# A change to a kernel

A Trainium2 kernel in raw Bass. Each change is traced through the code before it is run; then its result is given, and at the end why.

## The inputs

From the reference program:

~~~python
kernel_name = 'mk_adaln_d2_jaxref_r8_20d611'
~~~

The reference program's inputs, by name, type and shape:

~~~text
L0_attn_x: float32 [8, 256, 256]
L0_attn_Wq: float32 [256, 256]
L0_attn_Wk: float32 [256, 64]
L0_attn_Wv: float32 [256, 64]
L0_attn_Wo: float32 [256, 256]
L0_ffn_W1: float32 [1024, 256]
L0_ffn_W2: float32 [256, 1024]
L0_ffn_W3: float32 [1024, 256]
L0_c: float32 [8, 256]
L0_wmod: float32 [256, 1536]
L1_attn_Wq: float32 [256, 2048]
L1_attn_bq: float32 [2048]
L1_attn_Wk: float32 [256, 128]
L1_attn_bk: float32 [128]
L1_attn_Wv: float32 [256, 128]
L1_attn_bv: float32 [128]
L1_attn_Wo: float32 [2048, 256]
L1_attn_bo: float32 [256]
L1_ffn_gate_w: float32 [16, 256]
L1_ffn_w13: float32 [16, 352, 256]
L1_ffn_w2: float32 [16, 256, 176]
L1_ffn_sw13: float32 [704, 256]
L1_ffn_sw2: float32 [256, 352]
L1_c: float32 [8, 256]
L1_wmod: float32 [256, 1536]
~~~

## The kernel

This version passes the check below. Parts that the changes do not touch are left out, as marked.

~~~python
from contextlib import ExitStack
import concourse.bass as bass
from concourse import mybir
import numpy as np
F32 = mybir.dt.float32
F32R = mybir.dt.float32r
BF16 = mybir.dt.bfloat16
ALU = mybir.AluOpType
ACT = mybir.ActivationFunctionType
AX = mybir.AxisListType
P = 128
NB = 8
T = 256
D = 256
KC = D // P
# ... lines 16 to 19 left out
HID = 1024
HT = HID // P
# ... lines 22 to 25 left out
MOE = EXP * INNER + SHARED
MT = (MOE + P - 1) // P
# ... lines 28 to 69 left out
def expert_rows():
    s = np.zeros((3 * NC, MT * P), np.uint16)
# ... lines 72 to 80 left out
def wait(eng, sem, b, per, n):
    v = b * per + n
    if isinstance(v, int) and v <= 0:
        return
    eng.wait_ge(sem, v)
def stand(eng, turns):
    eng.sem_inc(turns, 1)
class Steps:
    def __init__(self, sem, per):
        self.sem, self.per, self.b, self.n = sem, per, 0, 0
    def start(self, b):
        assert self.n in (0, self.per), (self.sem.name if hasattr(self.sem, "name") else "", self.n, self.per)
        self.b, self.n = b, 0
    def __call__(self, eng, ins, hold=True):
        ins.then_inc(self.sem, 1)
        self.n += 1
        if hold:
            eng.wait_ge(self.sem, self.b * self.per + self.n)
def adaln_two_layers(nc, x, consts, selrows, cT, wmod, wq, wk, wv, wo, w13, w2, wk1, wv1, bcol1, wo1, bo1,
                     gate, moe, gate_rows, out):
    ctx = ExitStack()
    with ctx:
        def sb(name, shape, dt=F32):
            return ctx.enter_context(nc.sbuf_tensor(name, shape, dt))
        def sem(name):
            return ctx.enter_context(nc.semaphore(name))
        XA = sb("residual", [P, NB * TT, D])
# ... lines 108 to 115 left out
        CT = sb("cond_T", [P, 2, KC, NB])
        CS = sb("cond_silu", [P, 2, KC, NB])
        MODC = sb("mod_cols", [P, 2, NB, 8])
# ... lines 119 to 126 left out
        XN = [sb("xn_attn", [P, TT, D]), sb("xn_ffn", [P, TT, D])]
        HTT = [sb("hT_attn", [P, KC, T]), sb("hT_ffn", [P, KC, T])]
        HFH = sb("hT_ffn_high", [P, KC, T], F32R)
        HFL = sb("hT_ffn_low", [P, KC, T], F32R)
        TH = [sb("tanh0", [P, T]), sb("tanh1", [P, T])]
        AG = [sb("act0", [P, T]), sb("act1", [P, T])]
        HB = [sb("hid0", [P, T]), sb("hid1", [P, T])]
        HH = [sb("hid_high0", [P, T], F32R), sb("hid_high1", [P, T], F32R)]
# ... lines 135 to 145 left out
        W2RAW = SETUP[:, 6144:8192].rearrange("p (a d) -> p a d", a=HT)
        W2PING = SETUP[:, 8192:10240].rearrange("p (a d) -> p a d", a=HT)
# ... lines 148 to 165 left out
        W2HI = s0("w2_hadamard_high", [P, HT, D], F32R)
        W2LO = s0("w2_hadamard_low", [P, HT, D], F32R)
# ... lines 168 to 178 left out
        MODR = PR[0][0:NB, :]
        GR = PR[1][0:NB, 0:2 * D].rearrange("b (s d) -> b s d", s=2)
        GT = PR[1][0:NB, 2 * D:4 * D].rearrange("b (s d) -> b s d", s=2)
# ... lines 182 to 187 left out
        LATE = MT - EARLY
# ... lines 189 to 192 left out
        SELC = sb("sel_expert", [3 * NC, MT * P], BF16)
# ... lines 194 to 196 left out
        PT1 = HTT[0]
        P1 = XN[0]
# ... lines 199 to 212 left out
        def moe_tile(j, k, h, rows):
            hi, lo, n = (WHI_A, WLO_A, j) if j < EARLY else (WHI_B, WLO_B, j - EARLY)
            at = (2 * h + k) * P
            return hi[:, n, at:at + rows], lo[:, n, at:at + rows]
# ... lines 217 to 219 left out
        PS = ctx.enter_context(nc.psum_tensor("psum", [P, 8, 512], F32))
# ... lines 221 to 223 left out
        OP = PS[:, 4, :]
        GUP = [PS[:, 5, :], PS[:, 6, :]]
        FO = PS[:, 7, :]
        CTX = [OP, ring[3]]
        CB = OP
        GUP1 = [PS[:, 5, :], PS[:, 6, :], PS[:, 3, :]]
        def bank1(j):
            last = MT - 1
            if j == last:
                return GUP1[1], j - 2
            return GUP1[j % 3], (j - 3 if j >= 3 else {0: last - 3, 1: last, 2: last - 1}[j] - MT)
        (ld_x, ld_consts, ld_w0, ld_w13, ld_w2, ld_mod, ld_wo1, ld_l1, ld_early, ld_sel) = (
            sem(n) for n in ("ld_x", "ld_constants", "ld_attn0", "ld_w13", "ld_w2raw", "ld_mod", "ld_wo1raw",
                             "ld_attn1", "ld_moe_early", "ld_sel"))
        ld_late = [sem(f"ld_moe_late{i}") for i in range(len(LOTS) - 1)]
        gates_stored, out_stored = sem("gates_stored"), sem("out_stored")
        dve_setup, pool_setup, act_setup = sem("dve_setup"), sem("pool_setup"), sem("act_setup")
        (cs_ready, mod_ps, mod_sb, modT_ps, modc_ready, gr_ready, w2_ps, w2_ping, w2_done, w2_split, w13_split,
         wo1_done, consts_ready, late_high, late_done, early_done) = (sem(n) for n in (
            "cond_ready", "mod_in_psum", "mod_in_sbuf", "modT_in_psum", "mod_cols_ready", "gate_rows_ready",
            "w2_in_psum", "w2_evacuated", "w2_ready", "w2_split", "w13_split", "wo1_ready", "consts_ready",
            "late_high", "late_done", "early_done"))
        def names(layer, which):
            return {n: sem(f"{n}_{layer}{which}") for n in (
                "gate_in", "mv", "rstd", "xn", "xnT", "hT", "hT_split", "x_done")}
        L = [dict(attn=names(0, "a"), ffn=names(0, "f")), dict(attn=names(1, "a"), ffn=names(1, "f"))]
        s = {n: sem(n) for n in (
            "q_ps", "k_ps", "v_ps", "rope_done", "qk_split", "v_done", "kst_ps", "kst_done", "qst_ps",
# ... lines 252 to 265 stand in the diff
            if isinstance(b, int):
                return XA[:, b * TT + tt, :]
            return XA[:, bass.ds(b * TT + tt, 1), :].rearrange("p a d -> p (a d)")
        def xboth(b):
            return XA[:, b * TT:(b + 1) * TT, :] if isinstance(b, int) else XA[:, bass.ds(b * TT, TT), :]
        def layer0_turns(eng, turn):
            turn(0, None, 1)
            turn(1, 0, 2)
            with eng.Fori(2, NB - 1) as i:
                turn(i, i - 1, i + 1)
            turn(NB - 1, NB - 2, None)
            turn(None, NB - 1, None)
        def layer1_turns(eng, turn):
            turn(0, None, None)
            turn(1, 0, None)
            with eng.Fori(2, NB) as i:
                turn(i, i - 1, i - 2)
            turn(None, NB - 1, NB - 2)
# ... lines 284 to 294 left out
        def _(sp):
# ... lines 296 to 307 left out
            sp.dma_start(XA[:, TT:NB * TT, :], x[T:NB * T, :].rearrange("(n p) d -> p n d", p=P)).then_inc(ld_x, 16)
# ... lines 309 to 323 left out
            def gate_row(layer, side, b):
                n = L[layer]["attn" if side == 0 else "ffn"]
                wait(sp, n["x_done"], b, 1, 0)
                src = gate_rows[layer, b:b + 1, side, :] if isinstance(b, int) else \
                    gate_rows[layer, bass.ds(b, 1), side, :]
# ... lines 329 to 341 left out
            def turn1(ia, jf, prev):
                if ia is not None:
                    gate_row(1, 0, ia)
                if prev is not None:
                    store(prev)
                if jf is not None:
                    gate_row(1, 1, jf)
            def store(b):
                wait(sp, L[1]["ffn"]["x_done"], b, 1, 1)
# ... lines 351 to 353 left out
            sp.wait_ge(L[0]["attn"]["x_done"], NB)
            sp.wait_ge(L[0]["ffn"]["x_done"], NB)
# ... lines 356 to 361 left out
            store(NB - 1)
            sp.wait_ge(out_stored, 16 * NB)
        @block.gpsimd
        def _(po):
            n_ = [0]
            def step(ins):
                n_[0] += 1
                ins.then_inc(pool_setup, 1)
                po.wait_ge(pool_setup, n_[0])
            step(po.memset(HALF[:, :], -0.5))
            norm_steps = {(l, w): Steps(ch[f"pool_{l}{w[0]}"], 1) for l in (0, 1) for w in ("attn", "ffn")}
            def norm(layer, which, b):
                side = 0 if which == "attn" else 1
                m = L[layer][which]
                st = norm_steps[layer, which]
                st.start(b)
                wait(po, m["mv"], b, 1, 1)
                wait(po, m["xn"], b, 1, 0)
# ... lines 380 to 400 stand in the diff
                while h > 1:
                    step(po.tensor_tensor(WO1RAW[:, 0:h, :], WO1RAW[:, 0:h, :], WO1RAW[:, h:2 * h, :], ALU.add))
                    h //= 2
                po.tensor_tensor(WO1[:, :], WO1RAW[:, 0, :], WO1RAW[:, 1, :], ALU.add).then_inc(wo1_done, 1)
                po.wait_ge(w2_done, 1)
                step(po.tensor_copy(W2HI[:, :, :], W2F[:, :, :]))
                po.tensor_tensor(W2LO[:, :, :], W2F[:, :, :], W2HI[:, :, :].bitcast(F32), ALU.subtract)\
                    .then_inc(w2_split, 1)
                po.wait_ge(ld_w13, 16)
                step(po.tensor_copy(W13H[:, :, :, :], W13RAW[:, :, :, :]))
                po.tensor_tensor(W13L[:, :, :, :], W13RAW[:, :, :, :], W13H[:, :, :, :].bitcast(F32), ALU.subtract)\
                    .then_inc(w13_split, 1)
            def early(b):
                hi, raw, lo = (w[:, b, :] if isinstance(b, int) else
                               w[:, bass.ds(b, 1), :].rearrange("p a n -> p (a n)") for w in (WHI_A, RAW_A, WLO_A))
                if isinstance(b, int) and b == 0:
                    po.wait_ge(ld_early, 16)
                po.tensor_copy(hi, raw).then_inc(early_done, 1)
                wait(po, early_done, b, 2, 1)
                stand(po, turns["pool"])
                po.tensor_tensor(lo, raw, hi.bitcast(F32), ALU.subtract).then_inc(early_done, 1)
# ... lines 422 to 432 stand in the diff
                        setup_splits()
                    for j in range(1, 6):
                        tile(j)
                    for g in range(KV):
                        wait(po, s["exp_done"], ia, 2 * KV, 2 * g + 2)
                        stand(po, turns["pool"])
                        pa = PR[g % 2][:, 0:4 * T].rearrange("p (r t) -> p r t", r=REP)[:, :, 0:P]
                        pb = PR[g % 2][:, 4 * T:6 * T].rearrange("p (r t) -> p r t", r=REP)
                        for pr in (pa, pb):
                            po.affine_select(out=pr, in_=pr, compare_op=ALU.is_ge, fill=0.0, base=0,
                                             pattern=[[0, REP], [1, P]], channel_multiplier=-1).then_inc(s["masked"], 1)
                        if g == 3:
                            tile(6)
                    if nxt is not None:
                        norm(0, "attn", nxt)
                    tile(7)
                    early(ia)
                else:
                    for j in range(1, HT):
                        tile(j)
            norm(0, "attn", 0)
# ... lines 454 to 465 stand in the diff
                        norm(1, "ffn", ia)
                    n = late_at(ia, jf, j)
                    if n is not None:
                        po.wait_ge(late_high, n + 1)
                        po.tensor_tensor(WLO_B[:, n, :], RAW_B[:, n, :], WHI_B[:, n, :].bitcast(F32), ALU.subtract)\
                            .then_inc(late_done, 1)
            layer1_turns(po, turn1)
        @block.scalar
        def _(act):
            act.wait_ge(ld_mod, 32)
            nc.scalar.activation(CS[:, :, :, :], CT[:, :, :, :], ACT.Tanh, scale=0.5).then_inc(act_setup, 1)
            act.wait_ge(w2_ps, 1)
            nc.scalar.activation(W2PING.rearrange("p a d -> p (a d)"), PS[:, 4:8, :].rearrange("p b n -> p (b n)"),
                                 ACT.Copy, scale=1.0 / 64).then_inc(w2_ping, 1)
            def split_hT(layer, b):
                m = L[layer]["ffn"]
                wait(act, m["hT"], b, 1, 1)
                nc.scalar.activation(HFH[:, :, :], HTT[1][:, :, :], ACT.Copy).then_inc(m["hT_split"], 1)
            def tanh0(b, j):
# ... lines 485 to 494 stand in the diff
                                         ACT.Copy).then_inc(s["qst_act"], 1)
                if ia is not None:
                    b = ia
                    if isinstance(b, int) and b == 0:
                        act.wait_ge(gates_stored, 32)
                        act.wait_ge(consts_ready, 1)
                    wait(act, s["v_ps"], b, 1, 1)
                    wait(act, s["pv_ps"], b, KV, 0)
                    nc.scalar.activation(VA[:, :, :, 0:DH], ring[3][:, 0:2 * 64].rearrange("p (t g d) -> p t g d", t=TT, g=KV),
                                         ACT.Copy).then_inc(s["v_done"], 1)
                if jf is not None:
                    split_hT(0, jf)
                tile(0)
                if ia is not None:
# ... lines 509 to 518 left out
                    nc.scalar.activation(NMT[:, :], ring[3][0:64, 0:T], ACT.Copy).then_inc(s["nmT_done"], 1)
# ... lines 520 to 529 left out
                    tile(7)
                    wait(act, s["ctxT_ps"], b, 1, 1)
                    nc.scalar.activation(CXT.rearrange("p k t -> p (k t)"), ring[0], ACT.Copy)\
                        .then_inc(s["ctxT_done"], 1)
                else:
                    for j in range(1, HT):
                        tile(j)
            layer0_turns(act, turn0)
# ... lines 538 to 544 stand in the diff
                    wait(act, s["kv1_ps"], b, 1, 1)
                    nc.scalar.activation(KT1, ring[1][:, 0:T], ACT.Identity, bias=BC1[:, 0:1]).then_inc(s["kv1_done"], 1)
                    nc.scalar.activation(VT1, ring[1][:, T:2 * T], ACT.Identity, bias=BC1[:, 1:2]).then_inc(s["kv1_done"], 1)
                if what == "scores":
                    wait(act, s["v1T_ps"], b, 1, 1)
                    nc.scalar.activation(V1.rearrange("p i d -> p (i d)"), ring[2][:, 0:T], ACT.Copy).then_inc(s["v1_done"], 1)
                if what == "softmax":
                    wait(act, s["nmb1"], b, 1, 1)
# ... lines 553 to 555 left out
                if what == "probsT":
                    wait(act, s["pT1_ps"], b, 1, 1)
                    nc.scalar.activation(PT1[:, :, :].rearrange("p i t -> p (i t)"), ring[2], ACT.Copy).then_inc(s["pT1_done"], 1)
                if what == "ctx":
                    wait(act, s["o1_ps"], b, 1, 1)
                    nc.scalar.activation(OT1, ring[1][:, 0:T], ACT.Copy).then_inc(s["o1_done"], 1)
# ... lines 562 to 566 left out
            def turn1(ia, jf, prev):
                if jf is not None:
                    if prev is not None:
                        wait(act, s["gu1_ps"], prev, MT, MT)
                    split_hT(1, jf)
                    wait(act, s["cT_ps"], jf, 1, 1)
                    if prev is not None:
                        wait(act, s["cb_ps"], prev, MT, MT)
                    nc.scalar.activation(CTT[:, :], ring[0].bitcast(BF16)[0:3 * NC, 0:T], ACT.Copy).then_inc(s["cT_done"], 1)
                    tanh1(jf, 0)
# ... lines 577 to 588 stand in the diff
            n_ = [0]
            def step(ins):
                n_[0] += 1
                ins.then_inc(dve_setup, 1)
                dve.wait_ge(dve_setup, n_[0])
            dve.wait_ge(ld_consts, 48)
            dve.tensor_copy(SELQ[:, :, :, :], SELQK[:, 0:S_K - S_Q].rearrange("p (r h n) -> p r h n", r=REP, h=2))
            dve.tensor_copy(SELK[:, :, :, :], SELQK[:, S_K - S_Q:S_ALL - S_Q].rearrange("p (c h n) -> p c h n", c=2, h=2))
# ... lines 597 to 601 left out
            step(dve.scalar_tensor_tensor(CS[:, :, :, :].rearrange("p l k b -> p (l k b)"),
                                          CS[:, :, :, :].rearrange("p l k b -> p (l k b)"), 1.0,
                                          CT[:, :, :, :].rearrange("p l k b -> p (l k b)"), ALU.add, ALU.mult))
            dve.tensor_scalar(CS[:, :, :, :], CS[:, :, :, :], 0.5, None, ALU.mult).then_inc(cs_ready, 1)
            norm_steps = {(l, w): Steps(ch[f"dve_n{l}{w[0]}"], 1) for l in (0, 1) for w in ("attn", "ffn")}
            def norm(layer, which, b):
                side = 0 if which == "attn" else 1
                m = L[layer][which]
                st = norm_steps[layer, which]
                st.start(b)
                if which == "ffn":
                    wait(dve, L[layer]["attn"]["x_done"], b, 1, 1)
                elif layer == 1:
                    wait(dve, L[0]["ffn"]["x_done"], b, 1, 1)
                stand(dve, turns["dve"])
                for tt in range(TT):
                    ins = dve.bn_stats(ST[side][:, tt, :], xtile(b, tt))
                st(dve, ins)
                stand(dve, turns["dve"])
                dve.bn_aggr(MV[side][:, 0, :], ST[side][:, 0, :])
                dve.bn_aggr(MV[side][:, 1, :], ST[side][:, 1, :]).then_inc(m["mv"], 1)
                wait(dve, m["mv"], b, 1, 1)
                wait(dve, m["rstd"], b, 1, 1)
                wait(dve, m["xnT"], b, 1, 0)
                for tt in range(TT):
# ... lines 627 to 632 stand in the diff
                mc = MODC[:, layer, b:b + 1, 4 * side:4 * side + 4] if isinstance(b, int) else \
                    MODC[:, layer, bass.ds(b, 1), 4 * side:4 * side + 4]
                dve.tensor_copy(MB_[side][:, :], mc.rearrange("p a c -> p (a c)")).then_inc(mod_cols_in[layer][side], 1)
                wait(dve, mod_cols_in[layer][side], b, 1, 1)
                wait(dve, m["xnT"], b, 1, 1)
                if which == "ffn":
                    wait(dve, m["hT_split"], b, 2, 0)
                for k in range(KC):
                    ins = dve.tensor_scalar(HTT[side][:, k, :], bank[:, k * T:(k + 1) * T], MB_[side][:, 2 + k:3 + k],
                                            MB_[side][:, k:k + 1], ALU.mult, ALU.add)
                ins.then_inc(m["hT"], 1)
            def residual(layer, which, b, ps, Y, st, filled, per, read, bias=None):
                m = L[layer][which]
                g = spread(GB_[0 if which == "attn" else 1][:, :].rearrange("p (a d) -> p a d", a=1), 1, TT)
                wait(dve, s[filled], b, per, per)
                wait(dve, m["gate_in"], b, 16, 16)
                src = ps.rearrange("p (t d) -> p t d", t=TT)
                if bias is not None:
                    dve.tensor_tensor(Y, src, spread(bias[:, :].rearrange("p (a d) -> p a d", a=1), 1, TT),
                                      ALU.add).then_inc(s[read], 1)
                    wait(dve, s[read], b, 1, 1)
                    st(dve, dve.tensor_tensor(Y, Y, g, ALU.mult))
                else:
                    dve.tensor_tensor(Y, src, g, ALU.mult).then_inc(s[read], 1)
                    wait(dve, s[read], b, 1, 1)
                dve.tensor_tensor(xboth(b), xboth(b), Y, ALU.add).then_inc(m["x_done"], 1)
            dve.wait_ge(ld_x, 16)
            norm(0, "attn", 0)
            for l in range(2):
                for c in range(3):
# ... lines 663 to 665 left out
                    dve.tensor_copy(MODR[:, c * 512:(c + 1) * 512], ring[c][0:NB, :]).then_inc(mod_sb, 1)
# ... lines 667 to 670 left out
                for a in range(2):
                    dve.tensor_copy(mc[:, a, 0, :, :], mt[:, a, 0, :, :])
                    ins = dve.tensor_scalar(mc[:, a, 1, :, :], mt[:, a, 1, :, :], 1.0, None, ALU.add)
                ins.then_inc(modc_ready, 1)
                g = MODR[:, :].rearrange("p (a c d) -> p a c d", a=2, c=3)[:, :, 2, :]
                step(dve.scalar_tensor_tensor(GT[:, :, :], g, -1.0, g, ALU.mult, ALU.max))
# ... lines 677 to 679 left out
                step(dve.tensor_scalar(GR[:, :, :], g, 0.0, 2.0, ALU.is_ge, ALU.mult))
                step(dve.tensor_scalar(GR[:, :, :], GR[:, :, :], -1.0, None, ALU.add))
                dve.tensor_tensor(GR[:, :, :], GR[:, :, :], GT[:, :, :], ALU.mult).then_inc(gr_ready, 1)
            dve.wait_ge(w2_ping, 1)
            for h, src, dst in ((1, W2PING, W2RAW), (2, W2RAW, W2PING), (4, W2PING, W2F[:, :, :])):
                v = src.rearrange("p (n s h) d -> p n s (h d)", s=2, h=h)
                o = dst.rearrange("p (n s h) d -> p n s (h d)", s=2, h=h)
                dve.tensor_tensor(o[:, :, 0, :], v[:, :, 0, :], v[:, :, 1, :], ALU.add)
                ins = dve.tensor_tensor(o[:, :, 1, :], v[:, :, 0, :], v[:, :, 1, :], ALU.subtract)
# ... lines 689 to 692 left out
            a0 = Steps(ch["dve_a0"], 6 + 1 + 4)
            f0 = Steps(ch["dve_f0"], HT)
            def rope(b, c):
# ... lines 696 to 701 left out
                dve.tensor_tensor(RT[0:rows, 0, :], ps[:, 0:T], cosT[0:rows, :], ALU.mult)
                dve.tensor_tensor(RT[0:rows, 1, :], ps[:, T:2 * T], sinT[0:rows, :], ALU.mult).then_inc(s["rope_done"], 1)
                wait(dve, s["rope_done"], b, 3, {0: 1, 2: 2, 1: 3}[c])
                a0(dve, dve.tensor_tensor(QR[0:rows, c, :], RT[0:rows, 0, :], RT[0:rows, 1, :], ALU.add))
                a0(dve, dve.tensor_copy(QH[0:rows, c, :], QR[0:rows, c, :]))
                dve.tensor_tensor(QL[0:rows, c, :], QR[0:rows, c, :], QH[0:rows, c, :].bitcast(F32),
                                  ALU.subtract).then_inc(s["qk_split"], 1)
            def hidden0(b, j):
                wait(dve, s["tanh0"], b, HT, j + 1)
                wait(dve, s["low0"], b, HT, j - 1)
                f0(dve, dve.scalar_tensor_tensor(AG[j % 2][:, :], TH[j % 2][:, :], 1.0, GUP[j % 2][:, 0:T],
                                                 ALU.add, ALU.mult))
                dve.tensor_tensor(HB[j % 2][:, :], AG[j % 2][:, :], GUP[j % 2][:, T:2 * T], ALU.mult).then_inc(s["hid0"], 1)
            def turn0(ia, jf, nxt):
# ... lines 716 to 718 left out
                def evac_qst(m, bank):
                    wait(dve, s["qst_ps"], ia, 4, m + 1)
                    dve.tensor_copy(QST[:, m // 2, 2:4, :].rearrange("p r t -> p (r t)"), ring[bank]).then_inc(s["qst_dve"], 1)
                if jf is not None:
                    f0.start(jf)
                    norm(0, "ffn", jf)
                if ia is not None:
                    b = ia
                    a0.start(b)
                    rope(b, 0)
# ... lines 729 to 734 stand in the diff
                    evac_qst(1, 1)
                    tile(1)
                    evac_qst(3, 2)
                    for g in range(KV):
                        c, gg = g // 4, g % 4
                        wait(dve, s["s_ps"], b, 2 * KV, 2 * g + 1)
                        dve.tensor_reduce(NM[:, 0, c, gg, :], SPB.rearrange("p (r t) -> p r t", r=REP), AX.X, ALU.max,
                                          negate=True).then_inc(s["max_done"], 1)
# ... lines 743 to 753 left out
                    for c in range(2):
                        ins = dve.tensor_tensor(NMS[:, :, :, 1, c, :], NM[:, :, c, :, :], NMS[:, :, :, 0, c, :].bitcast(F32),
                                                ALU.subtract)
# ... lines 757 to 771 left out
                    for n in range(4):
# ... lines 773 to 777 left out
                        for g in range(4):
                            ins = dve.tensor_tensor(
                                CX[:, tt, (4 * q + g) * 32:(4 * q + g + 1) * 32].rearrange("p (r d) -> p r d", r=REP),
                                v[:, g, :, 0:DH],
                                spread(rd[:, g, :].rearrange("p (r o) -> p r o", o=1), 2, DH), ALU.mult)
                        ins.then_inc(s["ctx_done"], 1)
                    if nxt is not None:
                        modulate(0, "attn", nxt, ring[3])
                    residual(0, "attn", b, ring[1], RT[:, :, :], a0, "wo_ps", 1, "wo_read")
                else:
                    for j in range(HT):
                        tile(j)
                if jf is not None:
                    residual(0, "ffn", jf, FO, XN[1][:, :, :], f0, "down0_used", HT, "ffn0_read")
            modulate(0, "attn", 0, ring[3])
# ... lines 793 to 809 stand in the diff
                dve.tensor_reduce(LMX[:, :], ring[2][:, 0:TT * EXP].rearrange("p (t e) -> p t e", t=TT), AX.X, ALU.max,
                                  negate=True).then_inc(s["lmax"], 1)
                wait(dve, s["lexp"], b, TT, TT)
                st(dve, dve.reciprocal(RZ[:, :], ZZ[:, :]))
                for tt in range(TT):
                    ins = dve.tensor_scalar(S18[:, tt, 0:EXP], SE[:, tt, :], RZ[:, tt:tt + 1], None, ALU.mult)
                st(dve, ins)
                stand(dve, turns["dve"])
                for tt in range(TT):
                    ins = dve.max(M8[:, tt, :], S18[:, tt, 0:EXP])
                st(dve, ins)
                st(dve, dve.memset(M8[:, :, TOPK:8], -1.0))
                stand(dve, turns["dve"])
                for tt in range(TT):
                    ins = dve.match_replace(RP[:, tt, :], M8[:, tt, :], S18[:, tt, :], 0.0)
                st(dve, ins)
                st(dve, dve.tensor_tensor(CW[:, :, 0:EXP], S18[:, :, 0:EXP], RP[:, :, 0:EXP], ALU.subtract))
                st(dve, dve.tensor_reduce(WS[:, :], CW[:, :, 0:EXP], AX.X, ALU.add))
                st(dve, dve.tensor_scalar(WS[:, :], WS[:, :], 1e-20, None, ALU.add))
                st(dve, dve.reciprocal(WS[:, :], WS[:, :]))
                for tt in range(TT):
                    ins = dve.tensor_scalar(CW[:, tt, 0:EXP], CW[:, tt, 0:EXP], WS[:, tt:tt + 1], 0.5, ALU.mult, ALU.mult)
                st(dve, ins)
                wait(dve, s["cT_ps"], b, 1, 0)
                st(dve, dve.tensor_copy(CSP[:, :, 0, :], CW[:, :, :]))
                st(dve, dve.tensor_tensor(CW2[:, :, :], CW[:, :, :], CSP[:, :, 0, :], ALU.subtract))
                st(dve, dve.tensor_copy(CSP[:, :, 1, :], CW2[:, :, :]))
                st(dve, dve.tensor_tensor(CW2[:, :, :], CW2[:, :, :], CSP[:, :, 1, :], ALU.subtract))
                dve.tensor_copy(CSP[:, :, 2, :], CW2[:, :, :]).then_inc(s["csplit"], 1)
            def chain(what, b):
# ... lines 840 to 844 left out
                if what == "softmax":
                    wait(dve, s["s1_ps"], b, 1, 1)
                    a1(dve, dve.tensor_reduce(NM1, ring[0].rearrange("p (t i) -> p t i", t=TT), AX.X, ALU.max, negate=True))
                    dve.tensor_scalar(NMB1, NM1, SC1, None, ALU.mult).then_inc(s["nmb1"], 1)
                    wait(dve, s["exp1"], b, TT, TT)
                    a1(dve, dve.reciprocal(RDN1, DEN1))
                    for tt in range(TT):
                        ins = dve.tensor_scalar(P1[:, tt, :], P1[:, tt, :], RDN1[:, tt:tt + 1], None, ALU.mult)
                    ins.then_inc(s["p1_norm"], 1)
                if what == "wo":
                    residual(1, "attn", b, ring[0], XN[0][:, :, :], a1, "wo1_ps", 1, "wo1_read", bias=BO1)
                if what == "norm2":
                    norm(1, "ffn", b)
                if what == "xnT2":
                    modulate(1, "ffn", b, ring[1])
# ... lines 860 to 877 stand in the diff
            def xnT(layer, which, b, bank):
                side = 0 if which == "attn" else 1
                m = L[layer][which]
                wait(pe, m["xn"], b, 1, 1)
                for k in range(KC):
                    for tt in range(TT):
# ... lines 884 to 892 stand in the diff
                        first = False
                return ins
            pe.wait_ge(ld_consts, 48)
            pe.wait_ge(cs_ready, 1)
            pe.wait_ge(ld_mod, 32)
            for l in range(2):
                if l == 1:
                    pe.wait_ge(mod_sb, 3)
                for c in range(3):
                    for k in range(KC):
                        ins = mm(ring[c][0:NB, :], CS[:, l, k, :], WMOD[:, l, k, c * 512:(c + 1) * 512],
# ... lines 904 to 908 left out
                for a in range(2):
                    for sc in range(2):
                        for k in range(KC):
                            col = (3 * a + sc) * D + k * P
                            at = ((a * 2 + sc) * KC + k) * NB
                            ins = nc.tensor.transpose(ring[3][:, at:at + NB], MODR[:, col:col + P], ident[0:NB, 0:NB])
                ins.then_inc(modT_ps, 1)
            pe.wait_ge(ld_w2, 16)
            for a in range(HT):
                ins = mm(PS[:, 4 + a // 2, (a % 2) * D:(a % 2 + 1) * D], had, W2RAW[:, a, :], start=True, stop=True)
            ins.then_inc(w2_ps, 1)
            pe.wait_ge(modc_ready, 2)
            xnT(0, "attn", 0, ring[3])
            pe.wait_ge(w2_ping, 1)
            pe.wait_ge(consts_ready, 1)
# ... lines 924 to 935 stand in the diff
                if j == 0:
                    wait(pe, s[read], b, 1, 0)
                for tt in range(TT):
                    for n, (hid, w) in enumerate(((HH, W[0]), (HH, W[1]), (HL, W[0]))):
                        ins = mm(FO[:, tt * D:(tt + 1) * D], hid[j % 2][:, tt * P:(tt + 1) * P], w,
                                 start=(j == 0 and tt == 0 and n == 0), stop=(j == per - 1 and n == 2),
                                 skip_group_check=True)
                ins.then_inc(s[used], 1)
            def turn0(ia, jf, nxt):
                def ffn(k):
                    if jf is not None:
                        if k + 1 < HT:
                            gu0(jf, k + 1)
                        down(jf, k, "low0", "down0_used", "ffn0_read", HT, (W2HI[:, k, :], W2LO[:, k, :]))
# ... lines 950 to 952 left out
                if ia is not None:
                    b = ia
                    H = HTT[0]
                    wait(pe, L[0]["attn"]["hT"], b, 1, 1)
# ... lines 957 to 975 left out
                if jf is not None:
                    wait(pe, s["hid0"], jf, HT, 0)
                    xnT(0, "ffn", jf, GUP[0])
                    gu0(jf, 0)
                if ia is not None:
# ... lines 981 to 987 left out
                    def q_stack(m, bank):
                        if bank == 3:
                            wait(pe, s["v_done"], b, 1, 1)
                        if bank == 2:
                            wait(pe, s["kst_done"], b, 1, 1)
                        for r2 in range(2):
                            for hl, src in enumerate((QH, QL)):
                                ins = mm(ring[bank][:, r2 * T:(r2 + 1) * T], SELQ[:, 2 * (m % 2) + r2, hl, :],
# ... lines 996 to 999 left out
                    ffn(0)
# ... lines 1001 to 1005 left out
                    for g in range(KV):
# ... lines 1007 to 1022 left out
                        if g == 1:
                            ffn(1)
                        if g == 5:
                            ffn(2)
                    ffn(3)
                    wait(pe, s["nm_split"], b, 1, 1)
                    stand(pe, turns["pe"])
# ... lines 1030 to 1033 left out
                    ffn(4)
# ... lines 1035 to 1046 left out
                    for g in range(KV):
# ... lines 1048 to 1057 left out
                        if g == 3:
                            ffn(5)
                    ffn(6)
# ... lines 1061 to 1067 left out
                    ffn(7)
# ... lines 1069 to 1077 left out
                    for tt in range(TT):
                        for k in range(KC):
                            ins = mm(ring[1][:, tt * D:(tt + 1) * D], CXT[:, k, tt * P:(tt + 1) * P], WO[:, k, :],
                                     start=(k == 0), stop=(k == KC - 1))
                    ins.then_inc(s["wo_ps"], 1)
                else:
                    for k in range(HT):
                        ffn(k)
# ... lines 1086 to 1092 stand in the diff
                    elif j == 0:
# ... lines 1094 to 1100 stand in the diff
                mm(CB[:, 0:T], SELC[:, j * P:(j + 1) * P], CTT[:, :], start=True, stop=True).then_inc(s["cb_ps"], 1)
            def down1(b, j):
                down(b, j, "low1", "down1_used", "ffn1_read", MT, moe_down(j, P))
            def chain(what, b):
                H = HTT[0]
                if what == "xnT":
                    wait(pe, s["wo1_read"], b, 1, 0)
                    xnT(1, "attn", b, ring[0])
                if what == "kv":
                    wait(pe, L[1]["attn"]["hT"], b, 1, 1)
                    wait(pe, L[1]["ffn"]["hT"], b, 1, 0)
# ... lines 1112 to 1142 left out
                if what == "xnT2":
                    xnT(1, "ffn", b, ring[1])
                if what == "logits":
                    wait(pe, L[1]["ffn"]["hT"], b, 1, 1)
                    for tt in range(TT):
                        for k in range(KC):
                            ins = mm(ring[2][:, tt * EXP:(tt + 1) * EXP], HTT[1][:, k, tt * P:(tt + 1) * P], GW[:, k, :],
                                     start=(k == 0), stop=(k == KC - 1))
# ... lines 1151 to 1157 stand in the diff
                if jf is not None:
                    wait(pe, s["csplit"], jf, 1, 1)
                    wait(pe, s["wo1_read"], jf, 1, 1)
                    stand(pe, turns["pe"])
                    for tt in range(TT):
                        ins = nc.tensor.transpose(ring[0].bitcast(BF16)[0:3 * NC, tt * P:(tt + 1) * P],
                                                  CSP[:, tt, :, :].rearrange("p h e -> p (h e)"), IDB[:, :])
                    ins.then_inc(s["cT_ps"], 1)
# ... lines 1166 to 1168 left out
                for j in range(MT - 1):
                    if jf is not None:
                        if j + 2 < MT:
# ... lines 1172 to 1180 left out
            down1(NB - 1, MT - 1)
def kernel(**inputs):
# ... lines 1183 to 1197 left out
    def tiles(w):
        return np.concatenate([w, np.zeros((MT * P - MOE, D), w.dtype)]).reshape(MT, P, D)
    def halves(which):
        return tiles(half(which)).transpose(0, 2, 1).reshape(MT, KC, P, P).transpose(2, 0, 1, 3)
    down = tiles(np.concatenate([a["L1_ffn_w2"].transpose(0, 2, 1).reshape(EXP * INNER, D), a["L1_ffn_sw2"].T]))
    arrays = {
        "x": a["L0_attn_x"].reshape(NB * T, D),
# ... lines 1205 to 1220 left out
        "moe": np.concatenate([halves(0).reshape(P, MT, KC * P), halves(1).reshape(P, MT, KC * P),
# ... lines 1222 to 1225 left out
    gate_rows = nc.dram_tensor("gate_rows", (2, NB, 2, D), F32, kind="Internal").ap()
    out = nc.dram_tensor("out_x", (NB * T, D), F32, kind="ExternalOutput").ap()
    adaln_two_layers(nc, *args, gate_rows, out)
    r = run_bass_kernel_spmd(nc, [arrays], core_ids=[0])
    return r.results[0]["out_x"].reshape(NB, T, D)
~~~

## The check

Each version is built for the chip and then run in the instruction-level simulator with its race detector on. The run must end, and the outputs must be finite and agree with the reference within bounds. A version can fail by a data race, a semaphore race, a deadlock, NaN or inf, wrong values, a read of memory that it has not written, or a refusal by the build. The simulator fills memory that was never written with NaN and refuses most reads of bytes that still belong to an earlier tile.

## Change 1, to the kernel above

~~~diff
--- before.py
+++ after.py
@@ -252,14 +252,13 @@
             "qst_act", "qst_dve", "s_ps", "max_done", "nm_split", "nmT_ps", "nmT_done", "rows_in",
             "st_ps", "exp_done", "masked", "pv_ps", "o_done", "oT_ps", "ctx_done", "ctxT_ps", "ctxT_done",
             "wo_ps", "wo_read",
-            "gu0_ps", "tanh0", "hid0", "low0", "down0_used", "ffn0_read",
-            "gu1_ps", "cb_ps", "tanh1", "hid1", "low1", "down1_used", "ffn1_read",
+            "gu0_ps", "tanh0", "hid0", "high0", "low0", "down0_used", "ffn0_read",
+            "gu1_ps", "cb_ps", "tanh1", "act1", "gated1", "hid1", "high1", "low1", "down1_used", "ffn1_read",
             "kv1_ps", "kv1_done", "v1T_ps", "v1_done", "s1_ps", "nmb1", "exp1", "p1_norm", "pT1_ps", "pT1_done",
             "o1_ps", "o1_done", "wo1_ps", "wo1_read",
             "lg_ps", "lmax", "lexp", "csplit", "cT_ps", "cT_done")}
-        ch = {k: sem("steps_" + k) for k in ("dve_a0", "dve_f0", "dve_a1", "dve_r1", "dve_f1", "dve_n0a", "dve_n0f",
-                                             "dve_n1a", "dve_n1f", "pool_0a", "pool_0f", "pool_1a", "pool_1f",
-                                             "pool_h0", "pool_h1")}
+        ch = {k: sem("steps_" + k) for k in ("dve_a0", "dve_f0", "dve_a1", "dve_r1", "dve_n0a", "dve_n0f",
+                                             "dve_n1a", "dve_n1f", "pool_0a", "pool_0f", "pool_1a", "pool_1f")}
         mod_cols_in = [[sem(f"mod_cols_in_{l}{w}") for w in "af"] for l in range(2)]
         turns = {e: sem("turns_" + e) for e in ("dve", "pe", "pool")}
         def xtile(b, tt):
@@ -380,21 +379,10 @@
                 stand(po, turns["pool"])
                 st(po, po.tensor_scalar(VE[side][:, :], MV[side][:, :, 1], EPS, None, ALU.add))
                 po.tensor_tensor(RS[side][:, :], VE[side][:, :], HALF[:, :], ALU.pow).then_inc(m["rstd"], 1)
-            def split_tile(j, b, per, hid, used, low, st):
-                wait(po, s[hid], b, per, j + 1)
-                wait(po, s[used], b, per, j - 1)
-                stand(po, turns["pool"])
-                st(po, po.tensor_copy(HH[j % 2][:, :], HB[j % 2][:, :]))
+            def low_tile(j, b, per, high, low):
+                wait(po, s[high], b, per, j + 1)
                 po.tensor_tensor(HL[j % 2][:, :], HB[j % 2][:, :], HH[j % 2][:, :].bitcast(F32), ALU.subtract)\
                     .then_inc(s[low], 1)
-            h0 = Steps(ch["pool_h0"], HT)
-            h1 = Steps(ch["pool_h1"], MT)
-            def split_hT(layer, b):
-                m = L[layer]["ffn"]
-                wait(po, m["hT"], b, 1, 1)
-                wait(po, m["hT_split"], b, 2, 1)
-                po.tensor_tensor(HFL[:, :, :], HTT[1][:, :, :], HFH[:, :, :].bitcast(F32), ALU.subtract)\
-                    .then_inc(m["hT_split"], 1)
             def setup_splits():
                 po.wait_ge(ld_wo1, 16)
                 h = HEADS1 // 2
@@ -422,11 +410,9 @@
             def turn0(ia, jf, nxt):
                 def tile(j):
                     if jf is not None:
-                        split_tile(j, jf, HT, "hid0", "down0_used", "low0", h0)
-                if jf is not None:
-                    h0.start(jf)
+                        low_tile(j, jf, HT, "high0", "low0")
+                if jf is not None:
                     norm(0, "ffn", jf)
-                    split_hT(0, jf)
                 tile(0)
                 if ia is not None:
                     if isinstance(ia, int) and ia == 0:
@@ -454,12 +440,10 @@
             layer0_turns(po, turn0)
             def turn1(ia, jf, prev):
                 if jf is not None:
-                    h1.start(jf)
-                    split_hT(1, jf)
-                    split_tile(0, jf, MT, "hid1", "down1_used", "low1", h1)
+                    low_tile(0, jf, MT, "high1", "low1")
                 for j in range(MT - 1):
                     if jf is not None:
-                        split_tile(j + 1, jf, MT, "hid1", "down1_used", "low1", h1)
+                        low_tile(j + 1, jf, MT, "high1", "low1")
                     if ia is not None and STEPS1.get(j) == "norm":
                         norm(1, "attn", ia)
                     if ia is not None and STEPS1.get(j) == "norm2":
@@ -485,10 +469,15 @@
                 wait(act, s["gu0_ps"], b, HT, j + 1)
                 wait(act, s["hid0"], b, HT, j - 1)
                 nc.scalar.activation(TH[j % 2][:, :], GUP[j % 2][:, 0:T], ACT.Tanh, scale=0.5).then_inc(s["tanh0"], 1)
+            def high_tile(j, b, per, hid, used, high):
+                wait(act, s[hid], b, per, j + 1)
+                wait(act, s[used], b, per, j - 1)
+                nc.scalar.activation(HH[j % 2][:, :], HB[j % 2][:, :], ACT.Copy).then_inc(s[high], 1)
             def turn0(ia, jf, nxt):
                 def tile(j):
                     if jf is not None:
                         tanh0(jf, j)
+                        high_tile(j, jf, HT, "hid0", "down0_used", "high0")
                 def evac_qst(m, bank):
                     wait(act, s["qst_ps"], ia, 4, m + 1)
                     nc.scalar.activation(QST[:, m // 2, 0:2, :].rearrange("p r t -> p (r t)"), ring[bank],
@@ -538,7 +527,7 @@
             def tanh1(b, j):
                 bank, _ = bank1(j)
                 wait(act, s["gu1_ps"], b, MT, j + 1)
-                wait(act, s["hid1"], b, MT, j - 1)
+                wait(act, s["gated1"], b, MT, j - 1)
                 nc.scalar.activation(TH[j % 2][:, :], bank[:, 0:T], ACT.Tanh, scale=0.5).then_inc(s["tanh1"], 1)
             def chain(what, b):
                 if what == "kv":
@@ -577,12 +566,15 @@
                 for j in range(MT - 1):
                     if jf is not None:
                         tanh1(jf, j + 1)
+                        high_tile(j, jf, MT, "hid1", "down1_used", "high1")
                     if ia is not None:
                         chain(STEPS1.get(j), ia)
                     n = late_at(ia, jf, j)
                     if n is not None:
                         act.wait_ge(ld_late[max(i for i in range(len(ld_late)) if LOTS[i] <= n)], 16)
                         nc.scalar.activation(WHI_B[:, n, :], RAW_B[:, n, :], ACT.Copy).then_inc(late_high, 1)
+                if jf is not None:
+                    high_tile(MT - 1, jf, MT, "hid1", "down1_used", "high1")
             layer1_turns(act, turn1)
         @block.vector
         def _(dve):
@@ -627,6 +619,11 @@
                     ins = dve.tensor_scalar(XN[side][:, tt, :], xtile(b, tt), MV[side][:, tt, 0:1],
                                             RS[side][:, tt:tt + 1], ALU.subtract, ALU.mult)
                 ins.then_inc(m["xn"], 1)
+            def low_hT(layer, b):
+                m = L[layer]["ffn"]
+                wait(dve, m["hT_split"], b, 2, 1)
+                dve.tensor_tensor(HFL[:, :, :], HTT[1][:, :, :], HFH[:, :, :].bitcast(F32), ALU.subtract)\
+                    .then_inc(m["hT_split"], 1)
             def modulate(layer, which, b, bank):
                 side = 0 if which == "attn" else 1
                 m = L[layer][which]
@@ -729,6 +726,7 @@
                     rope(b, 2)
                 if jf is not None:
                     modulate(0, "ffn", jf, GUP[0])
+                    low_hT(0, jf)
                 if ia is not None:
                     rope(b, 1)
                     tile(0)
@@ -793,17 +791,24 @@
             layer0_turns(dve, turn0)
             a1 = Steps(ch["dve_a1"], 3)
             r1 = Steps(ch["dve_r1"], 14)
-            f1 = Steps(ch["dve_f1"], 2 * MT)
             step(dve.memset(S18[:, :, :], -1.0))
             step(dve.memset(CW[:, :, :], 0.5))
-            def hidden1(b, j):
-                bank, _ = bank1(j)
-                wait(dve, s["tanh1"], b, MT, j + 1)
-                wait(dve, s["low1"], b, MT, j - 1)
-                f1(dve, dve.scalar_tensor_tensor(AG[j % 2][:, :], TH[j % 2][:, :], 1.0, bank[:, 0:T], ALU.add, ALU.mult))
-                f1(dve, dve.tensor_tensor(AG[j % 2][:, :], AG[j % 2][:, :], bank[:, T:2 * T], ALU.mult))
-                wait(dve, s["cb_ps"], b, MT, j + 1)
-                dve.tensor_tensor(HB[j % 2][:, :], AG[j % 2][:, :], CB[:, 0:T], ALU.mult).then_inc(s["hid1"], 1)
+            def gated1(b, j):
+                if j < MT:
+                    bank, _ = bank1(j)
+                    wait(dve, s["tanh1"], b, MT, j + 1)
+                    dve.scalar_tensor_tensor(AG[j % 2][:, :], TH[j % 2][:, :], 1.0, bank[:, 0:T], ALU.add, ALU.mult)\
+                        .then_inc(s["act1"], 1)
+                if j > 0:
+                    wait(dve, s["gated1"], b, MT, j)
+                    wait(dve, s["cb_ps"], b, MT, j)
+                    wait(dve, s["low1"], b, MT, j - 2)
+                    dve.tensor_tensor(HB[(j - 1) % 2][:, :], AG[(j - 1) % 2][:, :], CB[:, 0:T], ALU.mult)\
+                        .then_inc(s["hid1"], 1)
+                if j < MT:
+                    wait(dve, s["act1"], b, MT, j + 1)
+                    dve.tensor_tensor(AG[j % 2][:, :], AG[j % 2][:, :], bank[:, T:2 * T], ALU.mult)\
+                        .then_inc(s["gated1"], 1)
             def route(b, st):
                 st.start(b)
                 wait(dve, s["lg_ps"], b, 1, 1)
@@ -860,18 +865,21 @@
                 if what == "route":
                     route(b, r1)
             def turn1(ia, jf, prev):
+                if jf is not None:
+                    low_hT(1, jf)
                 if prev is not None:
-                    residual(1, "ffn", prev, FO, XN[1][:, :, :], f1, "down1_used", MT, "ffn1_read")
-                if jf is not None:
-                    f1.start(jf)
-                    hidden1(jf, 0)
+                    residual(1, "ffn", prev, FO, XN[1][:, :, :], None, "down1_used", MT, "ffn1_read")
+                if jf is not None:
+                    gated1(jf, 0)
                 for j in range(MT - 1):
                     if jf is not None:
-                        hidden1(jf, j + 1)
+                        gated1(jf, j + 1)
                     if ia is not None:
                         chain(STEPS1.get(j), ia)
+                if jf is not None:
+                    gated1(jf, MT)
             layer1_turns(dve, turn1)
-            residual(1, "ffn", NB - 1, FO, XN[1][:, :, :], f1, "down1_used", MT, "ffn1_read")
+            residual(1, "ffn", NB - 1, FO, XN[1][:, :, :], None, "down1_used", MT, "ffn1_read")
         @block.tensor
         def _(pe):
             mm = nc.tensor.matmul
@@ -884,9 +892,11 @@
                         ins = nc.tensor.transpose(bank[:, k * T + tt * P:k * T + (tt + 1) * P],
                                                   XN[side][:, tt, k * P:(k + 1) * P], ident)
                 ins.then_inc(m["xnT"], 1)
-            def product3(out, terms, **kw):
+            def product3(out, terms, low_ready=None):
                 first = True
                 for mi, wi in ((0, 0), (0, 1), (1, 0)):
+                    if mi == 1 and low_ready is not None:
+                        low_ready()
                     for n, (w, m) in enumerate(terms):
                         last = mi == 1 and n == len(terms) - 1
                         ins = mm(out, w[wi], m[mi], start=first, stop=last)
@@ -924,12 +934,15 @@
             pe.wait_ge(ld_w0, 64)
             def gu0(b, j):
                 if j == 0:
-                    wait(pe, L[0]["ffn"]["hT_split"], b, 2, 2)
+                    wait(pe, L[0]["ffn"]["hT_split"], b, 2, 1)
+                    low = lambda: wait(pe, L[0]["ffn"]["hT_split"], b, 2, 2)
+                else:
+                    low = None
                 wait(pe, s["hid0"], b, HT, j - 1)
                 for h in range(2):
                     ins = product3(GUP[j % 2][:, h * T:(h + 1) * T],
                                    [((W13H[:, k, h, j * P:(j + 1) * P], W13L[:, k, h, j * P:(j + 1) * P]),
-                                     (HFH[:, k, :], HFL[:, k, :])) for k in range(KC)])
+                                     (HFH[:, k, :], HFL[:, k, :])) for k in range(KC)], low)
                 ins.then_inc(s["gu0_ps"], 1)
             def down(b, j, low, used, read, per, W):
                 wait(pe, s[low], b, per, j + 1)
@@ -1086,7 +1099,11 @@
             layer0_turns(pe, turn0)
             def gu1(b, j):
                 bank, before = bank1(j)
-                wait(pe, s["hid1"], b, MT, before + 1)
+                wait(pe, s["gated1"], b, MT, before + 1)
+                low = None
+                if j == 0:
+                    wait(pe, L[1]["ffn"]["hT_split"], b, 2, 1)
+                    low = lambda: wait(pe, L[1]["ffn"]["hT_split"], b, 2, 2)
                 if isinstance(b, int) and b == 0:
                     if j >= EARLY:
                         pe.wait_ge(late_done, j - EARLY + 1)
@@ -1094,7 +1111,7 @@
                         pe.wait_ge(early_done, 2 * EARLY)
                 for h in range(2):
                     ins = product3(bank[:, h * T:(h + 1) * T],
-                                   [(moe_tile(j, k, h, P), (HFH[:, k, :], HFL[:, k, :])) for k in range(KC)])
+                                   [(moe_tile(j, k, h, P), (HFH[:, k, :], HFL[:, k, :])) for k in range(KC)], low)
                 ins.then_inc(s["gu1_ps"], 1)
             def cb(b, j):
                 wait(pe, s["hid1"], b, MT, j)
@@ -1151,7 +1168,6 @@
                     ins.then_inc(s["lg_ps"], 1)
             def turn1(ia, jf, prev):
                 if jf is not None:
-                    wait(pe, L[1]["ffn"]["hT_split"], jf, 2, 2)
                     gu1(jf, 0)
                 if prev is not None:
                     down1(prev, MT - 1)
~~~

### Trace

1. Hunks in order.
 - Semaphores: adds `high0`, `act1`, `gated1`, `high1`; drops the step chains `dve_f1`, `pool_h0`, `pool_h1`.
 - Pool: `split_tile` becomes `low_tile` (writes HL only) and `split_hT` goes. `turn0` and `turn1` follow, the latter with `low_tile(0)` and then `low_tile(j + 1)` in the loop.
 - Scalar: new `high_tile` writes HH from HB. It follows each `tanh0(j)`, and follows `tanh1(j + 1)` as `high_tile(j)`, with a tail for MT-1. `tanh1` waits on `gated1`.
 - Vector: new `low_hT` writes HFL. `hidden1` becomes the skewed `gated1(j)`: act j, hid j-1, gate j, with a tail call at MT. `residual` gets `None` for `st`.
 - Tensor: `product3` takes `low_ready`; `gu0` and `gu1` wait for half of `hT_split` first; `gu1` waits on `gated1`; the wait at the top of `turn1` goes.

2. Legality and names. The Trainium skill lets ScalarE read and write SBUF. HH is F32R and gets an `ACT.Copy` from float32 HB, the same form as the existing HFH write. HFL moves from Pool to VectorE as a subtract of SBUF operands. `residual` touches `st` only when `bias` is given, and the layer 1 ffn calls give none, so `None` is never called. `ch["dve_f1"]` and the pool chains have no printed user left.

3. HFH and HFL. Can the tensor engine read HFL early? `gu1(b, 0)` waits `hT_split` >= 2b+1 before the high terms, and `low_ready` waits 2b+2 before `mi == 1`. The terms run (0,0), (0,1), (1,0), and only the last reads `m[1]` = HFL. Can HFL be overwritten while the previous turn reads it? `low_hT(1, jf)` waits 2b+1, posted by the scalar `split_hT`, which comes after `wait(act, s["gu1_ps"], prev, MT, MT)`. In layer 0 the scalar engine has already waited for the last `gu0_ps` in `tanh0(7)`. Both directions are ordered.

4. HB, HH, HL reuse. `hid` of tile j-1 waits `low1` >= b*MT + j-2, so tile j-3, the former holder of that half, is done; low follows high on `high1`. HH tile j waits `down1_used` >= b*MT + j-1, so `down` of tile j-2 is done, and HL follows through `high1`. Across turns, `residual(prev)` on VectorE waits `down1_used` = MT of the previous turn before `gated1(jf, 0)`, whatever the parity of MT.

5. AG reuse on VectorE. Act j writes AG[j%2], last read by hid j-2. Act j waits `tanh1` j+1. The scalar queue reaches `tanh1(j)` only after `high_tile(j-2)`, whose wait is `hid1` >= b*MT + j-1, the completion of hid j-2. That closes it. TH and the gate banks: `tanh1(j)` and `gu1(j)` wait on `gated1`, and that operation follows the wait on `act1`, so both bank reads are over.

6. Progress with the skew, layer 1. Which trip of each loop supplies tile n? VectorE: `gated1(jf, 0)` before the loop does act 0 and gate 0 and no hid. Trip j calls `gated1(jf, j + 1)`, which posts hid for tile j, bringing `hid1` to jf*MT + j+1. So after trip 0 `hid1` is 1; after trip 5 it is 6; after trip MT-2 it is MT-1, and the tail gives MT. Before the change, `hidden1(jf, 0)` plus trip j gave j+2.

7. Pool in trip j first calls `low_tile(j + 1, ...)`, whose wait is `s["high1"]` >= jf*MT + j+2. The scalar `high_tile(j + 1)` that posts this waits `hid1` >= jf*MT + j+2. By step 6 that count arrives only in VectorE trip j+1 (or in the tail when j = MT-2). So Pool trip j now leans on VectorE trip j+1. Is anything in between dependent the other way?

8. VectorE ends trip j with `chain(STEPS1.get(j), ia)`. For "norm2" the printed line is `norm(1, "ffn", b)`. It posts `mv` and then waits `wait(dve, m["rstd"], b, 1, 1)`. The only poster of `rstd` is Pool's `norm`, called in Pool trip j at `norm(1, "ffn", ia)`, under the same key of `STEPS1`, and it stands after `low_tile(j + 1)` in that trip.

9. Run it for turn (ia=1, jf=0), the first with both. Call the "norm2" key j.
 - VectorE: trip j posts `hid1` = j+1, enters the norm for b=1, waits `rstd` >= 2. Turn (0, None, None) raised it to 1 only.
 - Pool: trip j sits at `high1` >= j+2 and has not reached norm.
 - Scalar: whether or not its own chain lets it on, `high_tile(j + 1)` needs `hid1` >= j+2.
 - `hid1` = j+2 needs `gated1(0, j + 2)` on VectorE, which is behind the norm.
 The cycle is VectorE -> Pool -> Scalar -> VectorE. Queue order does not bend: a wait holds everything behind it on that engine.

10. Could another increment break it? `rstd`, `high1` and `hid1` each have one poster in layer 1. Could "norm2" lie outside the loop? Chain steps are called only inside `range(MT - 1)`, and the whole layer's ffn statistics come from it, so the key is in range. The values of `STEPS1` are left out, but any j there gives the same cycle. "norm" has the same Pool placement; its VectorE branch is among omitted lines, but would stall earlier in the same manner.

11. Did the earlier code avoid this? There, `split_tile(j + 1)` needed `hid1` >= j+2, which `hidden1(jf, j + 1)` posted in trip j ahead of the chain. The skew by one removed exactly that margin.

12. Remaining place: the tensor order. `cb(j)` waits `hid1` >= j, which now needs act j and so `gu1(j)`. The printed `if j + 2 < MT` suggests gate products run ahead, but the lines are partly omitted and are not needed here.

13. Weighing: buffer reuse and the split waits close. The cycle of step 9 depends on no timing and arises in the first overlapped turn of layer 1, before any output is stored from it. The forecast is a hang.

Verdict before the run: it deadlocks (chance of passing: 3 in 100).

### Result

The version deadlocked.

~~~text
DeadlockException: Deadlock detected!
simulate(): machine quiescent with 43 timeline(s) still parked — deadlock:
  core 0 I-1385: parked on SemWait { wait: SyncWait { sync_type: semaphore, id: 209, ant_name: Some("hid1"), wait_mode: sem_ge_imm, wait_value: Some(2), wait_reg: None }, receive_overhead_ns: 8 }
  core 0 I-3119: parked on SemWait { wait: SyncWait { sync_type: semaphore, id: 155, ant_name: Some("rstd_1a"), wait_mode: sem_ge_imm, wait_value: Some(2), wait_reg: None }, receive_overhead_ns: 11 }
  core 0 I-581: parked on SemWait { wait: SyncWait { sync_type: semaphore, id: 210, ant_name: Some("high1"), wait_mode: sem_ge_imm, wait_value: Some(2), wait_reg: None }, receive_overhead_ns: 35 }
  core 0 I-6230: parked on SemWait { wait: SyncWait { sync_type: semaphore, id: 209, ant_name: Some("hid1"), wait_mode: sem_ge_imm, wait_value: Some(2), wait_reg: None }, receive_overhead_ns: 29 }
[cut]
~~~

## Trying a fix

Steps 9 and 10 found it; the stall is at "norm", trip 0: VectorE needs `rstd_1a` 2, Pool `high1` 2, Scalar `hid1` 2; the other `hid1` wait is likely `cb`. The message is cut. Pool must ask in trip j only for tile j, with tile MT-1 in a tail.

~~~diff
--- before.py
+++ after.py
@@ -440,9 +440,7 @@
             layer0_turns(po, turn0)
             def turn1(ia, jf, prev):
-                if jf is not None:
-                    low_tile(0, jf, MT, "high1", "low1")
                 for j in range(MT - 1):
                     if jf is not None:
-                        low_tile(j + 1, jf, MT, "high1", "low1")
+                        low_tile(j, jf, MT, "high1", "low1")
                     if ia is not None and STEPS1.get(j) == "norm":
                         norm(1, "attn", ia)
@@ -454,4 +452,6 @@
                         po.tensor_tensor(WLO_B[:, n, :], RAW_B[:, n, :], WHI_B[:, n, :].bitcast(F32), ALU.subtract)\
                             .then_inc(late_done, 1)
+                if jf is not None:
+                    low_tile(MT - 1, jf, MT, "high1", "low1")
             layer1_turns(po, turn1)
         @block.scalar
~~~

In trip j, VectorE posts `hid1` for tile j before its chain, Scalar posts `high1` for it before its own, and Pool then reaches `norm` without needing trip j+1. Each turn still makes MT `low1` increments, the last in the tail. The remaining risk is the left-out tensor order in `turn1`, or a race in layer 1 that the stall hid; the printed waits on buffers and banks close, so a pass is likely. Chance of passing: 85 in 100.

The patched version passed the check.

The run confirms that the cycle is gone and shows no second fault; the patched version was not run on a chip. The patch cures the fault and gives up no part of the change, only Pool's one-tile lead. "Pool must ask in trip j only for tile j" is too strong: that holds only for waits ahead of its norm calls. VectorE's "norm" branch is left out, so placing the stall there was partly inferred.

## Why change 1 failed

The rule comes from the code: an engine does not pass its own wait, so no wait ahead of Pool's norm may need a count that VectorE posts only behind its wait for that norm. Before the change, `hidden1(jf, j + 1)` posted tile j+1 in trip j, ahead of the chain, which protected Pool's `split_tile(j + 1, ...)`.

A chip would hang too (not run). The Trainium skill's page "Debugging Trainium Hangs" lists unsatisfiable semaphore waits as a cause of hangs.

The trace in hindsight. The forecast of a hang was right. Steps 6 to 9 decided it. Step 9 ran the cycle at the "norm2" key, a place the run never reached; the stall came at the attention norm, which step 10 foresaw with "would stall earlier in the same manner". That part rested on VectorE's "norm" branch, which is left out. The result bears out that VectorE does wait there. Step 12 stayed partly open because of omitted lines; the tensor engine's wait is likely only a consequence, and the patched version passed with the tensor order untouched.

To carry over. When a producer in a software-pipelined loop is delayed by one tile, recount every consumer engine's wait per trip. Check that none placed before a handshake that the producer itself waits for needs a count that the producer posts only after that wait, for instance in trip j+1.
